# A change to a kernel

A Trainium2 kernel in raw Bass. Each change is traced through the code before it is run; then its result is given, and at the end why.

## The inputs

From the reference program:

~~~python
kernel_name = 'mk_seq_preln_d2_jaxref_r8_08bd29'
~~~

The reference program's inputs, by name, type and shape:

~~~text
L0_attn_x: float32 [4, 512, 128]
L0_attn_w_qkv: float32 [128, 384]
L0_attn_scale: float32 [16, 1, 1]
L0_attn_w_out: float32 [128, 128]
L0_attn_b_out: float32 [128]
L0_ffn_router_w: float32 [128, 16]
L0_ffn_router_b: float32 [16]
L0_ffn_w1: float32 [16, 128, 256]
L0_ffn_b1: float32 [16, 256]
L0_ffn_w2: float32 [16, 256, 128]
L0_ffn_b2: float32 [16, 128]
L1_attn_W_attn: float32 [3072, 128]
L1_attn_b_attn: float32 [3072]
L1_attn_W_proj: float32 [128, 1024]
L1_attn_b_proj: float32 [128]
L1_ffn_w_router: float32 [128, 8]
L1_ffn_w1: float32 [8, 128, 512]
L1_ffn_b1: float32 [8, 512]
L1_ffn_w2: float32 [8, 512, 128]
L1_ffn_b2: float32 [8, 128]
~~~

## The kernel

This version passes the check below. Parts that the changes do not touch are left out, as marked.

~~~python
import math
from contextlib import ExitStack
import numpy as np
import concourse.bass as bass
from concourse import mybir
F32 = mybir.dt.float32
F32R = mybir.dt.float32r
ALU = mybir.AluOpType
ACT = mybir.ActivationFunctionType
AX = mybir.AxisListType
P = 128
EPS = 1e-5
# ... lines 13 to 17 left out
def apart(eng, passed):
    eng.sem_inc(passed, 1)
def need(eng, sem, value):
    if isinstance(value, int) and value <= 0:
        return
    eng.wait_ge(sem, value)
class Steps:
    def __init__(self, eng, sem, it, per, before=0, per_trip=None):
        self.eng, self.sem, self.per, self.n = eng, sem, per, 0
        self.base = it * (per if per_trip is None else per_trip) + before
    def inc(self, ins):
        ins.then_inc(self.sem, 1)
        self.n += 1
    def wait(self, n=None):
        self.eng.wait_ge(self.sem, self.base + (self.n if n is None else n))
    def close(self):
        assert self.n == self.per, (self.n, self.per)
def build(nc, a, out):
    B, N, C = a["x"].shape
    NT = N // P
    T = B * NT
    H = 16
    D1 = a["wv1"].shape[1] // H
    TOT = P * NT * (NT + 1) // 2
    OFF = [P * i * (i + 1) // 2 for i in range(NT)]
    SLOTS = H * NT
    E0, _, I0 = a["w1_0"].shape
    E1, _, I1 = a["w1_1"].shape
    with ExitStack() as ctx:
# ... lines 47 to 50 left out
        x_tok = sb("x_tok", [P, T, C])
        ident = sb("ident", [P, P])
# ... lines 53 to 59 left out
        scale0 = sb("scale0", [P, 4])
        scale_in = sb("scale_in", [P, 4])
        bo0 = sb("bo0", [P, C])
        bo1 = sb("bo1", [P, C])
        bv1 = sb("bv1", [P, H * D1])
        bqk_in = sb("bqk_in", [P, 2, H])
        bqs = sb("bqs", [P, H])
# ... lines 67 to 73 left out
        banks = [ctx.enter_context(nc.psum_tensor(f"bank{i}", [P, 512], F32)) for i in range(8)]
# ... lines 75 to 77 left out
        passed = sem("passed")
# ... lines 79 to 85 left out
        with nc.Block() as block:
# ... lines 87 to 97 left out
            def _(pool):
# ... lines 99 to 113 left out
                c.wait()
# ... lines 115 to 117 left out
                c.wait()
                c.close()
        def attention(layer):
            L1 = layer == 1
            with ExitStack() as at:
                def sbt(name, shape, dt=F32):
                    return at.enter_context(nc.sbuf_tensor(f"{name}{layer}", shape, dt))
                def s_(name):
                    return at.enter_context(nc.semaphore(f"{name}{layer}"))
                UNITS = H if L1 else 4
                PER = H // UNITS
                NCH = H * D1 // P if L1 else 1
                VW = D1 if L1 else 32
# ... lines 131 to 136 stand in the diff
                sd = sbt("sd", [P, NT])
                rs = sbt("rs", [P, NT])
                xn = sbt("xn", [P, NT, C])
                wq = sbt("wq", [P, UNITS, P])
                wk = sbt("wk", [P, UNITS, P])
                wv = sbt("wv", [P, H * D1 if L1 else C])
                wo = sbt("wo", [P, NCH, C])
                xb_next = sbt("xb_next", [P, N])
                xb = sbt("xb", [P, N])
                q_full = sbt("q_full", [P, N])
                k_full = sbt("k_full", [P, N])
                q_hi = sbt("q_hi", [P, 2, N], F32R)
                q_lo = sbt("q_lo", [P, 2, N], F32R) if L1 else None
                k_st = sbt("k_st", [P, 2, N], F32R)
                q_head = None if L1 else sbt("q_head", [P, 2, N], F32R)
# ... lines 152 to 159 stand in the diff
                    adj = sbt("adj", [P, TOT])
                    rq_full = sbt("rq_full", [P, N])
# ... lines 162 to 169 left out
                    KEEP = max(1, int(N * 0.2)) - 1
                    PAD = -KEEP % 8
# ... lines 172 to 181 stand in the diff
                var_ready = s_("var_ready")
                root_ready = s_("root_ready")
                xn_ready = s_("xn_ready")
                n_filled = s_("n_filled")
                n_read = s_("n_read")
                xb_ready = s_("xb_ready")
                v_proj = s_("v_proj")
                v_ready = s_("v_ready")
                q_proj = s_("q_proj")
                k_proj = s_("k_proj")
                q_copied = s_("q_copied")
                k_copied = s_("k_copied")
                q_rounded = s_("q_rounded")
                k_rounded = s_("k_rounded")
                lo_ready = s_("lo_ready")
                head_ready = s_("head_ready")
# ... lines 198 to 207 stand in the diff
                rank_q = s_("rank_q")
# ... lines 209 to 265 stand in the diff
                def pe_rank_unit(pe, n, k):
                    need(pe, n_read, n * NB + k)
                    w = wq if k == 1 else wk
                    pe.matmul(n_bank[:], w[:, 0, :], xb_next[:], start=True, stop=True).then_inc(n_filled, 1)
                def pe_rank_scores(pe, n, i):
# ... lines 271 to 273 left out
                    K, rows = P * (i + 1), slice(i * P, (i + 1) * P)
# ... lines 275 to 277 left out
                def pe_decay(pe, n, i):
# ... lines 279 to 288 left out
                    mm.then_inc(n_filled, 1)
                def pe_score(pe, b, m):
                    h, i = divmod(m, NT)
                    u = h // PER
                    K = P * (i + 1)
                    dst = s_bank[m % 2][:, 0:K]
                    rows = slice(i * P, (i + 1) * P)
                    need(pe, biased, b * SLOTS + m - 1)
                    if i == 0:
                        need(pe, lo_ready, b * UNITS * LOS + LOS * (u + 1))
                    if L1:
                        pe.matmul(dst, q_hi[:, u % 2, rows], k_st[:, u % 2, 0:K], start=True, stop=False)
                        mm = pe.matmul(dst, q_lo[:, u % 2, rows], k_st[:, u % 2, 0:K], start=False, stop=True)
                    else:
                        if i == 0:
                            need(pe, head_ready, b * H + h + 1)
# ... lines 305 to 329 stand in the diff
                        mm = pe.matmul(bank[row:row + VW, i * P:(i + 1) * P],
                                       v_st[:, kb, h * VW:(h + 1) * VW],
# ... lines 332 to 348 stand in the diff
                                pe_rank_unit(pe, b + 1, 1)
                            if L1 and s == R_K:
                                pe_rank_unit(pe, b + 1, 2)
                            if L1 and R_S <= s < R_S + NT:
# ... lines 353 to 374 stand in the diff
                        pe_rank_unit(pe, 0, 1)
                        pe_rank_unit(pe, 0, 2)
                        for i in range(NT):
# ... lines 378 to 391 stand in the diff
                                           .rearrange("p a c -> p (a c)")))
                    c.wait()
                    apart(dve, passed)
                    for i in range(NT):
                        c.inc(dve.bn_aggr(mv[:, i, :], st[:, i, :]))
                    c.wait()
                    dve.tensor_scalar(ve[:], mv[:, :, 1], EPS, None, ALU.add).then_inc(var_ready, 1)
                def dve_norm2(dve, c, n):
                    need(dve, root_ready, n + 1)
                    c.inc(dve.reciprocal(rs[:], sd[:]))
                    c.wait()
                    for i in range(NT):
                        ins = dve.tensor_scalar(xn[:, i, :], x_tok[:, bass.ds(n * NT + i, 1), :]
                                                .rearrange("p a c -> p (a c)"), mv[:, i, 0:1], rs[:, i:i + 1],
                                                ALU.subtract, ALU.mult)
                    ins.then_inc(xn_ready, 1)
                NORM_STEPS = 2 * NT + 1
                def dve_relu(dve, c, n, i):
                    K = P * (i + 1)
                    need(dve, n_filled, n * NB + 4 + i)
                    dve.scalar_tensor_tensor(out=rl[:, i, 0:K], in0=n_bank[:, 0:K], scalar=0.0,
                                             in1=rneg[:, N - K:N], op0=ALU.min, op1=ALU.mult).then_inc(n_read, 1)
                    need(dve, n_read, n * NB + 4 + i)
                    dve.memset(rl[:, i, 0:1], 0.0).then_inc(relu_ready, 1)
                def dve_decay(dve, c, n, i):
                    K = P * (i + 1)
                    need(dve, n_filled, n * NB + 4 + NT + i)
                    dve.scalar_tensor_tensor(out=w0[:, i, 0:K], in0=n_bank[:, 0:K], scalar=-1.0,
                                             in1=causal[:, N - K:N], op0=ALU.mult, op1=ALU.add).then_inc(n_read, 1)
                def dve_top(dve, c, r):
                    src = w0 if r == 0 else w1
                    c.wait()
# ... lines 424 to 427 left out
                def dve_take(dve, c, r, tiles):
                    src = w0 if r == 0 else w1
                    c.wait(c.mark)
# ... lines 431 to 435 left out
                def dve_penalty(dve, c):
                    c.wait()
                    for i in range(NT):
                        K = P * (i + 1)
                        c.inc(dve.tensor_scalar(w1[:, i, 0:K], w1[:, i, 0:K], TAKEN / 2, MASKED, ALU.is_gt, ALU.mult))
                    c.wait()
# ... lines 442 to 470 stand in the diff
                    dve.tensor_copy(q_hi[:, u % 2, :], q_full[:]).then_inc(q_rounded, 1)
                def dve_bias(dve, b, m):
                    K = P * (m % NT + 1)
                    k = m % NP
                    need(dve, scores, b * SLOTS + m + 1)
                    need(dve, transposed, b * SLOTS + m - NP + 1)
                    apart(dve, passed)
# ... lines 478 to 513 stand in the diff
                                dve_decay(dve, c, b + 1, s - R_D)
                            r, part = divmod(s - R_TOP, 3)
                            if 0 <= r < ROUNDS:
# ... lines 517 to 521 left out
                                    dve_take(dve, c, r, (3,))
                                else:
# ... lines 524 to 540 stand in the diff
                            dve.memset(w0[:, i, K:K + PAD], SENTINEL).then_inc(preset, 1)
                        dve.wait_ge(preset, NT)
                    else:
# ... lines 544 to 550 stand in the diff
                    if L1:
                        for i in range(NT):
# ... lines 553 to 581 stand in the diff
                    act.activation(rq_full[:], n_bank[:], ACT.Identity, bias=bqs[:, 0:1],
                                   scale=-1.0 / math.sqrt(D1)).then_inc(n_read, 1)
                    need(act, n_read, n * NB + 2)
                    act.activation(rq_hi[:], rq_full[:], ACT.Copy).then_inc(rank_q, 1)
                def act_rank_k(act, n):
                    need(act, n_filled, n * NB + 3)
# ... lines 588 to 630 stand in the diff
                            if L1 and s == R_Q:
# ... lines 632 to 660 stand in the diff
                    need(pool, v_proj, n * NV)
                    apart(pool, passed)
                    pool.tensor_copy(xb[:], xb_next[:]).then_inc(xb_ready, 1)
# ... lines 664 to 688 left out
                def pool_head(pool, b, h):
                    need(pool, scores, b * SLOTS + (h - 1) * NT)
                    apart(pool, passed)
# ... lines 692 to 721 stand in the diff
                        for dst, name in ((wq, "wq"), (wk, "wk"), (wv, "wv"), (wo, "wo")):
                            sp.dma_start(dst[:], a[f"{name}{layer}"]).then_inc(w_loaded, 16)
                        sp.wait_ge(w_loaded, 64)
                    @block.tensor
                    def _(pe):
                        pe_program(pe)
                    @block.vector
                    def _(dve):
                        dve_program(dve)
                    @block.scalar
                    def _(act):
# ... lines 733 to 736 left out
        def experts(layer):
            E, I, TOPK = (E0, I0, 4) if layer == 0 else (E1, I1, 1)
# ... lines 739 to 742 left out
            NF = I // P
# ... lines 744 to 746 left out
            TC = T // CH
            w1d, w2d = a[f"w1_{layer}"], a[f"w2_{layer}"]
            with ExitStack() as at:
                def sbt(name, shape, dt=F32):
                    return at.enter_context(nc.sbuf_tensor(f"m{layer}_{name}", shape, dt))
                def s_(name):
                    return at.enter_context(nc.semaphore(f"m{layer}_{name}"))
# ... lines 754 to 1096 left out
    C = x.shape[-1]
    H = i["L0_attn_scale"].shape[0]
    d0 = C // H
    D1 = i["L1_attn_W_attn"].shape[0] // 3 // H
# ... lines 1101 to 1103 left out
        return np.repeat(w.T.reshape(C, H, 1, D1), 2, axis=2).reshape(C, H, 2 * D1)
# ... lines 1105 to 1107 left out
    scale = i["L0_attn_scale"].reshape(4, 4)
# ... lines 1109 to 1124 left out
        E, _, F = i[f"L{n}_ffn_w1"].shape
# ... lines 1126 to 1137 left out
~~~

## The check

Each version is built for the chip and then run in the instruction-level simulator with its race detector on. The run must end, and the outputs must be finite and agree with the reference within bounds. A version can fail by a data race, a semaphore race, a deadlock, NaN or inf, wrong values, a read of memory that it has not written, or a refusal by the build. The simulator fills memory that was never written with NaN and refuses most reads of bytes that still belong to an earlier tile.

## Change 1, to the kernel above

~~~diff
--- before.py
+++ after.py
@@ -131,6 +131,19 @@
                 AHEAD = 4
                 NP = 8
                 LOS = 2 if L1 else 4
+                TURN = 7
+                OUTS = ((3, (0, 1)), (6, (2, 3))) if L1 else ((3, (0, 1, 2, 3)),)
+                V_SLOTS = (18, 22, 26, 30, 42, 46, 50, 54) if L1 else (18, 42)
+                XB_SLOT = 54 if L1 else 40
+                NV = len(V_SLOTS)
+                NO = len(OUTS)
+                GROUP = 2 * NT if L1 else SLOTS
+                OEV = SLOTS // GROUP
+                SUMS = 2 * NT if L1 else PER * NT
+                HG = GROUP // NT
+                HR = P // HG
+                R_T, R_Q, R_K, R_S, R_D, R_TOP, R_PEN, R_ADJ = 8, 9, 10, 11, 15, 19, 58, 60
+                NB = 3 + 2 * NT if L1 else 1
                 st = sbt("st", [P, NT, 6])
                 mv = sbt("mv", [P, NT, 2])
                 ve = sbt("ve", [P, NT])
@@ -152,8 +165,10 @@
                 v_st = sbt("v_st", [P, NT, H * VW])
                 probs = sbt("probs", [P, NP, N])
                 rowmin = sbt("rowmin", [P, NP])
-                rsum = sbt("rsum", [P, NP])
-                rinv = sbt("rinv", [P, NP])
+                rsum = sbt("rsum", [P, 2 * SUMS])
+                rinv = sbt("rinv", [P, NT, HG])
+                rinv_wide = sbt("rinv_wide", [P, NT, P])
+                rb = sbt("spread_inv", [P, N])
                 pt = sbt("pt", [P, 2, N])
                 yt = sbt("yt", [P, NCH, N])
                 if L1:
@@ -172,10 +187,9 @@
                     ROUNDS = (KEEP + PAD) // 8
                 s_bank = banks[0:2]
                 t_bank = banks[2:4]
-                q_bank, k_bank = (banks[4], banks[4]) if L1 else (banks[4], banks[7])
+                turn_bank = banks[4]
                 n_bank = banks[5]
-                o_bank = [banks[6], banks[7] if L1 else banks[6]]
-                v_bank = [banks[5], banks[4]]
+                o_bank = banks[6:8] if L1 else [banks[6]]
                 w_loaded = s_("w_loaded")
                 preset = s_("preset")
                 dve_step = s_("dve_step")
@@ -198,10 +212,14 @@
                 scores = s_("scores")
                 biased = s_("biased")
                 exped = s_("exped")
-                scaled = s_("scaled")
                 transposed = s_("transposed")
-                pt_ready = s_("pt_ready")
+                pt_act = s_("pt_act")
+                pt_dve = s_("pt_dve")
                 pv_done = s_("pv_done")
+                inverted = s_("inverted")
+                widened = s_("widened")
+                spread = s_("spread")
+                spread_copied = s_("spread_copied")
                 o_ready = s_("o_ready")
                 out_proj = s_("out_proj")
                 x_ready = s_("x_ready")
@@ -209,57 +227,76 @@
                 rank_k = s_("rank_k")
                 rank_lo = s_("rank_lo")
                 relu_ready = s_("relu_ready")
-                START = {"transposed": 4, "pv_done": 2, "pt_ready": 2, "scores": 1, "o_ready": 2,
-                         "out_proj": 1, "x_ready": 1}
+                from_one = {s.name for s in (pv_done, spread, spread_copied, inverted, o_ready, out_proj, x_ready)}
                 def need(eng, sem, value):
                     if isinstance(value, int) and value <= 0:
                         return
-                    eng.wait_ge(sem, value + started.get(sem.name, 0))
-                started = {sem.name: START[n] for n, sem in (
-                    ("transposed", transposed), ("pv_done", pv_done), ("pt_ready", pt_ready),
-                    ("scores", scores), ("o_ready", o_ready), ("out_proj", out_proj), ("x_ready", x_ready))}
+                    eng.wait_ge(sem, value + (sem.name in from_one))
                 def start(eng, sems):
                     for sem in sems:
-                        eng.sem_inc(sem, started[sem.name])
-                NV = H * D1 // 512 * NT if L1 else 1
-                OEV = NCH
-                NB = 3 + 2 * NT if L1 else 1
-                XB_SLOT = 53 if L1 else 40
+                        eng.sem_inc(sem, 1)
                 def unit_at(s):
                     h, i = divmod(s, NT)
                     if i or h % PER:
                         return None
                     return h // PER + (2 if L1 else 1)
-                R_T, R_Q, R_K, R_S, R_D, R_TOP, R_PEN, R_ADJ = 2, 3, 4, 6, 10, 15, 55, 60
-                def pe_unit(pe, b, u):
+                def outs_before(b, s):
+                    return (b + s // SLOTS - 1) * NO + sum(o < s % SLOTS for o, _ in OUTS)
+                def values_before(b, s):
+                    return (b + s // SLOTS) * NV + NV // 2 + sum(v < s % SLOTS for v in V_SLOTS)
+                def copied_by_dve(m):
+                    return m % NT in () if L1 else m % NT == 3
+                def pt_wait(eng, b, m):
+                    h, i = divmod(m, NT)
+                    per = sum(copied_by_dve(j) for j in range(NT))
+                    by_dve = sum(copied_by_dve(j) for j in range(i + 1))
+                    if copied_by_dve(m):
+                        need(eng, pt_dve, (b * H + h) * per + by_dve)
+                    else:
+                        need(eng, pt_act, (b * H + h) * (NT - per) + i + 1 - by_dve)
+                def turn_free(pe, b, s):
+                    need(pe, x_ready, outs_before(b, s))
+                    need(pe, v_ready, values_before(b, s))
+                def pe_q(pe, b, u):
                     if not L1 or u % UNITS == 0:
                         need(pe, xb_ready, b + u // UNITS + 1)
-                    need(pe, q_copied, b * UNITS + u)
+                    need(pe, k_copied, b * UNITS + u)
+                    pe.matmul(turn_bank[:], wq[:, u % UNITS, :], xb[:], start=True, stop=True).then_inc(q_proj, 1)
+                def pe_k(pe, b, u):
+                    need(pe, q_copied, b * UNITS + u + 1)
+                    pe.matmul(turn_bank[:], wk[:, u % UNITS, :], xb[:], start=True, stop=True).then_inc(k_proj, 1)
+                def pe_value(pe, n, j, units):
+                    need(pe, k_copied, units)
+                    need(pe, v_ready, n * NV + j)
+                    if j < NV // 2:
+                        need(pe, n_read, n * NB + 1)
+                        src = xb_next
+                    else:
+                        need(pe, xb_ready, n + 1)
+                        src = xb
                     if L1:
-                        need(pe, k_copied, b * UNITS + u)
-                    pe.matmul(q_bank[:], wq[:, u % UNITS, :], xb[:], start=True, stop=True).then_inc(q_proj, 1)
-                    need(pe, *((q_copied, b * UNITS + u + 1) if L1 else (k_copied, b * UNITS + u)))
-                    pe.matmul(k_bank[:], wk[:, u % UNITS, :], xb[:], start=True, stop=True).then_inc(k_proj, 1)
-                def pe_values(pe, n):
-                    need(pe, xb_ready, n + 1)
-                    need(pe, n_read, (n + 1) * NB)
-                    need(pe, k_copied, n * UNITS + (2 if L1 else 1))
-                    for m in range(NV):
-                        if m >= 2:
-                            need(pe, v_ready, n * NV + m - 1)
-                        bank = v_bank[m % 2]
-                        if L1:
-                            kb, half = divmod(m, NV // NT)
-                            mm = pe.matmul(bank[:], xb[:, kb * P:(kb + 1) * P],
-                                           wv[:, half * 512:(half + 1) * 512], start=True, stop=True)
-                        else:
-                            for kb in range(NT):
-                                mm = pe.matmul(bank[:, kb * P:(kb + 1) * P], xb[:, kb * P:(kb + 1) * P],
-                                               wv[:], start=True, stop=True)
-                        mm.then_inc(v_proj, 1)
+                        half, kb = divmod(j, NT)
+                        mm = pe.matmul(turn_bank[:], src[:, kb * P:(kb + 1) * P],
+                                       wv[:, half * 512:(half + 1) * 512], start=True, stop=True)
+                    else:
+                        for kb in range(NT):
+                            mm = pe.matmul(turn_bank[:, kb * P:(kb + 1) * P], src[:, kb * P:(kb + 1) * P],
+                                           wv[:], start=True, stop=True)
+                    mm.then_inc(v_proj, 1)
+                def pe_out(pe, n, part):
+                    _, tiles = OUTS[part]
+                    need(pe, o_ready, (n + 1) * OEV)
+                    need(pe, x_ready, n * NO + part)
+                    if not (isinstance(n, int) and n == B - 1):
+                        need(pe, k_copied, n * UNITS + unit_after(SLOTS + OUTS[part][0]))
+                    for i in tiles:
+                        for ch in range(NCH):
+                            mm = pe.matmul(turn_bank[:, i * P:(i + 1) * P], yt[:, ch, i * P:(i + 1) * P],
+                                           wo[:, ch, :], start=(ch == 0), stop=(ch == NCH - 1))
+                    mm.then_inc(out_proj, 1)
                 def pe_next_x(pe, n):
                     need(pe, xn_ready, n + 1)
-                    need(pe, v_ready, n * NV)
+                    need(pe, n_read, n * NB)
                     for i in range(NT):
                         mm = pe.transpose(n_bank[:, i * P:(i + 1) * P], xn[:, i, :], ident[:])
                     mm.then_inc(n_filled, 1)
@@ -305,25 +342,35 @@
                         mm = pe.matmul(dst, q_head[:, h % 2, rows], k_st[:, u % 2, 0:K], start=True, stop=True)
                     mm.then_inc(scores, 1)
                 def pe_transpose(pe, b, s):
-                    need(pe, scaled, b * SLOTS + s + 1)
-                    need(pe, pt_ready, b * SLOTS + s - 1)
+                    need(pe, exped, b * SLOTS + s + 1)
+                    pt_wait(pe, b, s - 2)
                     for kb in range(s % NT + 1):
                         mm = pe.transpose(t_bank[s % 2][:, kb * P:(kb + 1) * P],
                                           probs[:, s % NP, kb * P:(kb + 1) * P], ident[:])
                     mm.then_inc(transposed, 1)
+                def pe_spread(pe, b, n):
+                    need(pe, widened, b * OEV + n + 1)
+                    need(pe, spread_copied, b * OEV + n)
+                    need(pe, o_ready, b * OEV + n)
+                    bank = o_bank[(n + 1) % 2] if L1 else banks[7]
+                    for i in range(NT):
+                        mm = pe.matmul(bank[:, i * P:(i + 1) * P],
+                                       rinv_wide[:, i, :], ident[:],
+                                       start=True, stop=True)
+                    mm.then_inc(spread, 1)
                 def pe_pv(pe, b, s):
-                    h, i = divmod(s, NT)
-                    need(pe, pt_ready, b * SLOTS + s + 1)
-                    if s == 0:
+                    h, i = divmod(s % SLOTS, NT)
+                    pt_wait(pe, b, s)
+                    if s % SLOTS == 0:
+                        need(pe, v_ready, (b + s // SLOTS) * NV + NV // 2)
+                    if s % SLOTS == SLOTS // 2:
                         need(pe, v_ready, (b + 1) * NV)
-                    if L1:
-                        bank, row = o_bank[h // 2 % 2], (h % 2) * D1
-                        if s % (2 * NT) == 0:
-                            need(pe, o_ready, b * OEV + s // (2 * NT) - 1)
-                    else:
-                        bank, row = o_bank[0], 32 * (h // 4)
-                        if s == 0:
-                            need(pe, o_ready, b * OEV)
+                    if s % GROUP == 0:
+                        need(pe, o_ready, b * OEV + s // GROUP - (1 if L1 else 0))
+                        if L1:
+                            need(pe, spread_copied, b * OEV + s // GROUP)
+                    bank = o_bank[s // GROUP % 2] if L1 else o_bank[0]
+                    row = (h % 2) * D1 if L1 else 32 * (h // 4)
                     for kb in range(i + 1):
                         first = kb == 0 and (L1 or (i == 0 and h % 4 == 0))
                         last = kb == i and (L1 or h % 4 == 3)
@@ -332,17 +379,9 @@
                                        pt[:, s % 2, kb * P:(kb + 1) * P],
                                        start=first, stop=last, skip_group_check=True)
                     mm.then_inc(pv_done, 1)
-                def pe_out(pe, b, last):
-                    need(pe, o_ready, (b + 1) * OEV)
-                    need(pe, v_ready, (b + (1 if last else 2)) * NV)
-                    for i in range(NT):
-                        for ch in range(NCH):
-                            mm = pe.matmul(banks[4][:, i * P:(i + 1) * P], yt[:, ch, i * P:(i + 1) * P],
-                                           wo[:, ch, :], start=(ch == 0), stop=(ch == NCH - 1))
-                    mm.then_inc(out_proj, 1)
-                def pe_body(pe, b, last):
-                    for s in range(SLOTS):
-                        if not last:
+                def pe_slots(pe, b, slots, last):
+                    for s in slots:
+                        if s < SLOTS and not last and s >= TURN:
                             if s == R_T:
                                 pe_next_x(pe, b + 1)
                             if L1 and s == R_Q:
@@ -353,22 +392,34 @@
                                 pe_rank_scores(pe, b + 1, s - R_S)
                             if L1 and R_D <= s < R_D + NT:
                                 pe_decay(pe, b + 1, s - R_D)
-                        u = unit_at(s)
-                        if u is not None and (u < UNITS or not last):
-                            if u == (1 if not L1 else 2):
-                                need(pe, x_ready, b)
-                            pe_unit(pe, b, u)
+                        for k, product in ((0, pe_q), (1, pe_k)):
+                            u = unit_at(s - k)
+                            if s >= k and u is not None and (u < UNITS or not last):
+                                if k == 0:
+                                    turn_free(pe, b, s)
+                                product(pe, b, u)
+                        if s in V_SLOTS:
+                            j = V_SLOTS.index(s)
+                            if j < NV // 2:
+                                pe_value(pe, b, j + NV // 2, b * UNITS + min(unit_after(s), UNITS if last else 99))
+                            elif not last:
+                                pe_value(pe, b + 1, j - NV // 2, b * UNITS + unit_after(s))
+                        for part, (o, _) in enumerate(OUTS):
+                            if s == SLOTS + o:
+                                pe_out(pe, b, part)
                         if s + AHEAD < SLOTS or not last:
                             pe_score(pe, b, s + AHEAD)
-                        pe_transpose(pe, b, s)
-                        if s >= 1:
+                        if 0 <= s and (s < SLOTS or not last):
+                            pe_transpose(pe, b, s)
+                        if s >= 1 and (s - 1 < SLOTS or not last):
                             pe_pv(pe, b, s - 1)
-                    pe_pv(pe, b, SLOTS - 1)
-                    if not last:
-                        pe_values(pe, b + 1)
-                    pe_out(pe, b, last)
+                        if s >= 0 and s % GROUP == GROUP - 1 and s < SLOTS:
+                            pe_spread(pe, b, s // GROUP)
+                def unit_after(s):
+                    h = s // NT
+                    return h // PER + (2 if L1 else 1) + 1
                 def pe_program(pe):
-                    start(pe, (transposed, pv_done, scores, out_proj))
+                    start(pe, (pv_done, spread, out_proj))
                     pe.wait_ge(w_loaded, 64)
                     pe_next_x(pe, 0)
                     if L1:
@@ -378,14 +429,15 @@
                             pe_rank_scores(pe, 0, i)
                         for i in range(NT):
                             pe_decay(pe, 0, i)
-                    for u in range(2 if L1 else 1):
-                        pe_unit(pe, 0, u)
-                    pe_values(pe, 0)
-                    for m in range(AHEAD):
-                        pe_score(pe, 0, m)
+                    for u in range(unit_at(0)):
+                        pe_q(pe, 0, u)
+                        pe_k(pe, 0, u)
+                    for j in range(NV // 2):
+                        pe_value(pe, 0, j, unit_at(0))
+                    pe_slots(pe, 0, range(-AHEAD, TURN), False)
                     with pe.Fori(0, B - 1) as b:
-                        pe_body(pe, b, False)
-                    pe_body(pe, B - 1, True)
+                        pe_slots(pe, b, range(TURN, SLOTS + TURN), False)
+                    pe_slots(pe, B - 1, range(TURN, SLOTS + TURN), True)
                 def dve_norm(dve, c, n):
                     for i in range(NT):
                         c.inc(dve.bn_stats(st[:, i, :], x_tok[:, bass.ds(n * NT + i, 1), :]
@@ -442,29 +494,30 @@
                     for i in range(NT):
                         blk = w1[:, i, P * i:P * (i + 1)]
                         c.inc(dve.tensor_tensor(blk, blk, notdiag[:], ALU.mult))
-                def dve_adj(dve, c):
+                def dve_adj(dve, c, n):
+                    need(dve, biased, n * SLOTS)
+                    apart(dve, passed)
                     c.wait()
                     for i in range(NT):
                         K = P * (i + 1)
                         c.inc(dve.tensor_tensor(adj[:, OFF[i]:OFF[i] + K], w1[:, i, 0:K], w0[:, i, 0:K], ALU.subtract))
                     c.wait()
                 RANK_STEPS = ROUNDS * 2 * NT + 3 * NT if L1 else 0
-                def dve_values(dve, c, n):
-                    need(dve, pv_done, n * SLOTS)
-                    for m in range(NV):
-                        need(dve, v_proj, n * NV + m + 1)
-                        bank = v_bank[m % 2]
-                        if L1:
-                            kb, half = divmod(m, NV // NT)
-                            cols = slice(half * 512, (half + 1) * 512)
-                            dve.tensor_tensor(v_st[:, kb, cols], bank[:], bv1[:, cols], ALU.add).then_inc(v_ready, 1)
-                        else:
-                            for kb in range(NT):
-                                for j in range(4):
-                                    dst = v_st[:, kb, :].rearrange("p (g j c) -> p g j c", g=4, j=4)[:, :, j, 8 * j:8 * j + 8]
-                                    src = bank[:, kb * P:(kb + 1) * P].rearrange("p (g j d) -> p g j d", g=4, j=4)[:, :, j, :]
-                                    ins = dve.tensor_copy(dst, src)
-                            ins.then_inc(v_ready, 1)
+                def dve_value(dve, n, j):
+                    half = j // (NV // 2)
+                    need(dve, pv_done, n * SLOTS - (0 if half else SLOTS // 2))
+                    need(dve, v_proj, n * NV + j + 1)
+                    if L1:
+                        kb = j % NT
+                        cols = slice(half * 512, (half + 1) * 512)
+                        dve.tensor_tensor(v_st[:, kb, cols], turn_bank[:], bv1[:, cols], ALU.add).then_inc(v_ready, 1)
+                    else:
+                        g = slice(2 * half, 2 * half + 2)
+                        for i in range(4):
+                            dst = v_st[:].rearrange("p k (g j c) -> p k g j c", g=4, j=4)[:, :, g, i, 8 * i:8 * i + 8]
+                            src = turn_bank[:].rearrange("p (k g j d) -> p k g j d", k=NT, g=4, j=4)[:, :, g, i, :]
+                            ins = dve.tensor_copy(dst, src)
+                        ins.then_inc(v_ready, 1)
                 def dve_round(dve, b, u):
                     need(dve, q_copied, b * UNITS + u + 1)
                     need(dve, scores, b * SLOTS + (u - 1) * PER * NT)
@@ -478,36 +531,73 @@
                     bias = adj[:, OFF[m % NT]:OFF[m % NT] + K] if L1 else pen0[:, N - K:N]
                     dve.tensor_tensor_reduce(probs[:, k, 0:K], s_bank[m % 2][:, 0:K], bias, 1.0, FLOOR,
                                              ALU.add, ALU.min, rowmin[:, k:k + 1]).then_inc(biased, 1)
-                def dve_scale(dve, c, b, m):
-                    K = P * (m % NT + 1)
-                    k = m % NP
-                    need(dve, exped, b * SLOTS + m + 1)
-                    if not L1 and m % NT == 0:
-                        c.inc(dve.tensor_scalar(rsum[:, k:k + 1], rsum[:, k:k + 1], 0.5, None, ALU.max))
+                def dve_copy(dve, b, s):
+                    K = P * (s % NT + 1)
+                    need(dve, transposed, b * SLOTS + s + 1)
+                    need(dve, pv_done, b * SLOTS + s - 1)
+                    dve.tensor_copy(pt[:, s % 2, 0:K], t_bank[s % 2][:, 0:K]).then_inc(pt_dve, 1)
+                def dve_invert(dve, c, b, g):
+                    need(dve, exped, b * SLOTS + (g + 1) * SUMS)
+                    src = rsum[:, (g % 2) * SUMS:(g % 2 + 1) * SUMS]
+                    if L1:
+                        need(dve, spread, b * OEV + g)
+                        dst = rinv[:]
+                    else:
+                        need(dve, spread, b * OEV)
+                        c.inc(dve.tensor_scalar(src, src, 0.5, None, ALU.max))
                         c.wait()
-                    c.inc(dve.reciprocal(rinv[:, k:k + 1], rsum[:, k:k + 1]))
+                        dst = rinv[:, :, g * PER:(g + 1) * PER]
+                    dve.reciprocal(dst, src.rearrange("p (h i) -> p i h", i=NT)).then_inc(inverted, 1)
+                    if (g + 1) * SUMS % GROUP == 0:
+                        need(dve, inverted, b * (SLOTS // SUMS) + g + 1)
+                        dve.tensor_copy(rinv_wide[:].rearrange("p i (h r) -> p i h r", r=HR),
+                                        rinv[:].unsqueeze(3).to_broadcast([P, NT, HG, HR])).then_inc(widened, 1)
+                def dve_outputs(dve, b, n):
+                    need(dve, pv_done, b * SLOTS + (n + 1) * GROUP)
+                    need(dve, spread_copied, b * OEV + n + 1)
+                    need(dve, out_proj, b * NO)
+                    dve.tensor_tensor(yt[:, n, :], o_bank[n % len(o_bank)][:], rb[:], ALU.mult).then_inc(o_ready, 1)
+                def dve_add(dve, c, n, part):
+                    _, tiles = OUTS[part]
+                    need(dve, out_proj, n * NO + part + 1)
+                    k = len(tiles)
+                    xs = x_tok[:, bass.ds(n * NT + tiles[0], k), :]
+                    o = turn_bank[:, tiles[0] * P:(tiles[-1] + 1) * P].rearrange("p (t c) -> p t c", c=C)
+                    c.inc(dve.tensor_tensor(xs, xs, o, ALU.add))
                     c.wait()
-                    dve.tensor_scalar(probs[:, k, 0:K], probs[:, k, 0:K], rinv[:, k:k + 1], None,
-                                      ALU.mult).then_inc(scaled, 1)
-                def scale_steps(first, last):
-                    return sum(1 if L1 or m % NT else 2 for m in range(first, last))
-                def dve_body(dve, c, b, last):
-                    for s in range(SLOTS):
-                        if not last:
-                            if s == 0:
-                                dve_norm(dve, c, b + 1)
-                            if s == 1:
-                                dve_norm2(dve, c, b + 1)
+                    bo = bo1 if L1 else bo0
+                    dve.tensor_tensor(xs, xs, bo[:].unsqueeze(1).to_broadcast([P, k, C]), ALU.add).then_inc(x_ready, 1)
+                def dve_slots(dve, c, b, slots, last):
+                    for s in slots:
+                        if s == TURN and not last:
+                            dve_norm(dve, c, b + 1)
                         u = unit_at(s)
-                        if u is not None and (u < UNITS or not last):
+                        if s >= 0 and u is not None and (u < UNITS or not last):
                             dve_round(dve, b, u)
+                        for part, (o, _) in enumerate(OUTS):
+                            if s == SLOTS + o:
+                                dve_add(dve, c, b, part)
                         if not last and L1 and s == R_ADJ:
-                            dve_adj(dve, c)
+                            dve_adj(dve, c, b + 1)
                         if s + AHEAD < SLOTS or not last:
                             dve_bias(dve, b, s + AHEAD)
-                        if s + 2 < SLOTS or not last:
-                            dve_scale(dve, c, b, s + 2)
-                        if not last and L1:
+                        if s == TURN and not last:
+                            dve_norm2(dve, c, b + 1)
+                        if s >= 0 and copied_by_dve(s) and (s < SLOTS or not last):
+                            dve_copy(dve, b, s)
+                        if s >= GROUP and s % GROUP == 1:
+                            dve_outputs(dve, b, s // GROUP - 1)
+                        if s in V_SLOTS:
+                            j = V_SLOTS.index(s)
+                            if j < NV // 2:
+                                dve_value(dve, b, j + NV // 2)
+                            elif not last:
+                                dve_value(dve, b + 1, j - NV // 2)
+                        if 0 <= s < SLOTS and s % SUMS == SUMS - 2:
+                            dve_invert(dve, c, b, s // SUMS)
+                        if s >= SLOTS and s % SUMS == SUMS - 2 and not last:
+                            dve_invert(dve, c, b + 1, s % SLOTS // SUMS)
+                        if not last and L1 and s >= TURN:
                             if R_S <= s < R_S + NT:
                                 dve_relu(dve, c, b + 1, s - R_S)
                             if R_D <= s < R_D + NT:
@@ -524,17 +614,8 @@
                                     dve_take(dve, c, r, (0, 1, 2))
                             if s == R_PEN:
                                 dve_penalty(dve, c)
-                    if not last:
-                        dve_values(dve, c, b + 1)
-                    need(dve, out_proj, b + 1)
-                    xs = x_tok[:, bass.ds(b * NT, NT), :]
-                    c.inc(dve.tensor_tensor(xs, xs, banks[4][:].rearrange("p (t c) -> p t c", c=C), ALU.add))
-                    c.wait()
-                    bo = bo1 if L1 else bo0
-                    dve.tensor_tensor(xs, xs, bo[:].unsqueeze(1).to_broadcast([P, NT, C]), ALU.add).then_inc(x_ready, 1)
-                    c.close()
                 def dve_program(dve):
-                    start(dve, (x_ready,))
+                    start(dve, (x_ready, o_ready, inverted))
                     if L1:
                         for i in range(NT):
                             K = P * (i + 1)
@@ -544,7 +625,7 @@
                         dve.wait_ge(x_loaded, 64)
                         dve.memset(v_st[:], 0.0).then_inc(preset, 1)
                         dve.wait_ge(preset, 1)
-                    head = NORM_STEPS + RANK_STEPS + scale_steps(0, 2)
+                    head = NORM_STEPS + RANK_STEPS
                     c = Steps(dve, dve_step, 0, head)
                     dve_norm(dve, c, 0)
                     dve_norm2(dve, c, 0)
@@ -553,29 +634,35 @@
                             dve_relu(dve, c, 0, i)
                         for i in range(NT):
                             dve_decay(dve, c, 0, i)
-                        need(dve, n_read, NB)
+                    for u in range(unit_at(0)):
+                        dve_round(dve, 0, u)
+                    for j in range(NV // 2):
+                        dve_value(dve, 0, j)
+                    if L1:
                         for r in range(ROUNDS):
                             dve_top(dve, c, r)
                             dve_take(dve, c, r, range(NT))
                         dve_penalty(dve, c)
-                        dve_adj(dve, c)
-                    for u in range(2 if L1 else 1):
-                        dve_round(dve, 0, u)
-                    dve_values(dve, c, 0)
-                    for s in range(-AHEAD, 0):
-                        dve_bias(dve, 0, s + AHEAD)
-                        if s + 2 >= 0:
-                            dve_scale(dve, c, 0, s + 2)
+                        dve_adj(dve, c, 0)
+                    dve_slots(dve, c, 0, range(-AHEAD, TURN), False)
                     c.close()
-                    per = NORM_STEPS + RANK_STEPS + scale_steps(2, SLOTS + 2) + 1
+                    tail = NO + (0 if L1 else SLOTS // SUMS)
+                    per = NORM_STEPS + RANK_STEPS + tail
+                    slots = range(TURN, SLOTS + TURN)
                     with dve.Fori(0, B - 1) as b:
-                        dve_body(dve, Steps(dve, dve_step, b, per, head), b, False)
-                    dve_body(dve, Steps(dve, dve_step, B - 1, scale_steps(2, SLOTS) + 1, head, per), B - 1, True)
+                        c = Steps(dve, dve_step, b, per, head)
+                        dve_slots(dve, c, b, slots, False)
+                        c.close()
+                    c = Steps(dve, dve_step, B - 1, tail, head, per)
+                    dve_slots(dve, c, B - 1, slots, True)
+                    c.close()
                 def act_root(act, n):
                     need(act, var_ready, n + 1)
                     act.activation(sd[:], ve[:], ACT.Sqrt).then_inc(root_ready, 1)
                 def act_next_x(act, n):
                     need(act, n_filled, n * NB + 1)
+                    need(act, v_proj, n * NV - NV // 2)
+                    need(act, xb_ready, n)
                     act.activation(xb_next[:], n_bank[:], ACT.Copy).then_inc(n_read, 1)
                 def act_rank_q(act, n):
                     need(act, n_filled, n * NB + 2)
@@ -588,43 +675,49 @@
                     act.activation(rk_full[:], n_bank[:], ACT.Identity, bias=bqk_in[:, 1, 0:1]).then_inc(n_read, 1)
                     need(act, n_read, n * NB + 3)
                     act.activation(rk_st[:], rk_full[:], ACT.Copy).then_inc(rank_k, 1)
-                def act_unit(act, b, u):
+                def act_q(act, b, u):
                     g = b * UNITS + u
                     need(act, q_proj, g + 1)
                     need(act, lo_ready, g * LOS)
                     if L1:
-                        act.activation(q_full[:], q_bank[:], ACT.Identity, bias=bqs[:, u % UNITS:u % UNITS + 1],
+                        act.activation(q_full[:], turn_bank[:], ACT.Identity, bias=bqs[:, u % UNITS:u % UNITS + 1],
                                        scale=-1.0 / math.sqrt(D1)).then_inc(q_copied, 1)
-                        need(act, k_proj, g + 1)
-                        act.activation(k_full[:], k_bank[:], ACT.Identity,
+                    else:
+                        act.activation(q_full[:], turn_bank[:], ACT.Copy,
+                                       scale=scale0[:, u % UNITS:u % UNITS + 1]).then_inc(q_copied, 1)
+                def act_k(act, b, u):
+                    g = b * UNITS + u
+                    need(act, k_proj, g + 1)
+                    if L1:
+                        act.activation(k_full[:], turn_bank[:], ACT.Identity,
                                        bias=bqk_in[:, 1, u % UNITS:u % UNITS + 1]).then_inc(k_copied, 1)
                     else:
-                        act.activation(q_full[:], q_bank[:], ACT.Copy,
-                                       scale=scale0[:, u % UNITS:u % UNITS + 1]).then_inc(q_copied, 1)
-                        need(act, k_proj, g + 1)
-                        act.activation(k_full[:], k_bank[:], ACT.Copy).then_inc(k_copied, 1)
+                        act.activation(k_full[:], turn_bank[:], ACT.Copy).then_inc(k_copied, 1)
                     need(act, k_copied, g + 1)
                     need(act, scores, b * SLOTS + (u - 1) * PER * NT)
                     act.activation(k_st[:, u % 2, :], k_full[:], ACT.Copy).then_inc(k_rounded, 1)
                 def act_exp(act, b, m):
                     K = P * (m % NT + 1)
-                    k = m % NP
+                    k, r = m % NP, m % (2 * SUMS)
                     need(act, biased, b * SLOTS + m + 1)
+                    if m % SUMS == 0:
+                        need(act, inverted, b * (SLOTS // SUMS) + m // SUMS - 1)
                     act.activation(probs[:, k, 0:K], probs[:, k, 0:K], ACT.Exp, bias=rowmin[:, k:k + 1],
-                                   scale=-1.0, accum_out=rsum[:, k:k + 1]).then_inc(exped, 1)
-                def act_evacuate(act, b, s):
+                                   scale=-1.0, accum_out=rsum[:, r:r + 1]).then_inc(exped, 1)
+                def act_copy(act, b, s):
                     K = P * (s % NT + 1)
                     need(act, transposed, b * SLOTS + s + 1)
                     need(act, pv_done, b * SLOTS + s - 1)
-                    act.activation(pt[:, s % 2, 0:K], t_bank[s % 2][:, 0:K], ACT.Copy).then_inc(pt_ready, 1)
-                def act_outputs(act, b, n):
-                    need(act, pv_done, b * SLOTS + (n + 1) * (SLOTS // OEV))
-                    need(act, out_proj, b)
-                    act.activation(yt[:, n, :], o_bank[n % 2][:], ACT.Copy).then_inc(o_ready, 1)
-                def act_body(act, b, last):
-                    for s in range(SLOTS):
-                        if not last:
-                            if s == 1:
+                    act.activation(pt[:, s % 2, 0:K], t_bank[s % 2][:, 0:K], ACT.Copy).then_inc(pt_act, 1)
+                def act_spread(act, b, n):
+                    need(act, spread, b * OEV + n + 1)
+                    need(act, o_ready, b * OEV + n)
+                    bank = o_bank[(n + 1) % 2] if L1 else banks[7]
+                    act.activation(rb[:], bank[:], ACT.Copy).then_inc(spread_copied, 1)
+                def act_slots(act, b, slots, last):
+                    for s in slots:
+                        if not last and s >= TURN:
+                            if s == TURN:
                                 act_root(act, b + 1)
                             if s == R_T:
                                 act_next_x(act, b + 1)
@@ -632,29 +725,30 @@
                                 act_rank_q(act, b + 1)
                             if L1 and s == R_K:
                                 act_rank_k(act, b + 1)
-                        u = unit_at(s)
-                        if u is not None and (u < UNITS or not last):
-                            act_unit(act, b, u)
-                        if s + 3 < SLOTS or not last:
+                        for k, step in ((0, act_q), (1, act_k)):
+                            u = unit_at(s - k)
+                            if s >= k and u is not None and (u < UNITS or not last):
+                                step(act, b, u)
+                        if s + 3 >= 0 and (s + 3 < SLOTS or not last):
                             act_exp(act, b, s + 3)
-                        act_evacuate(act, b, s)
-                        if s >= 2 and (s - 1) % (SLOTS // OEV) == 0:
-                            act_outputs(act, b, (s - 1) // (SLOTS // OEV) - 1)
-                    act_outputs(act, b, OEV - 1)
+                        if s >= 0 and not copied_by_dve(s) and (s < SLOTS or not last):
+                            act_copy(act, b, s)
+                        if s >= 0 and s % GROUP == GROUP - 1 and s < SLOTS:
+                            act_spread(act, b, s // GROUP)
                 def act_program(act):
-                    start(act, (pt_ready, o_ready))
+                    start(act, (spread_copied,))
                     act_root(act, 0)
                     act_next_x(act, 0)
                     if L1:
                         act_rank_q(act, 0)
                         act_rank_k(act, 0)
-                    for u in range(2 if L1 else 1):
-                        act_unit(act, 0, u)
-                    for m in range(3):
-                        act_exp(act, 0, m)
+                    for u in range(unit_at(0)):
+                        act_q(act, 0, u)
+                        act_k(act, 0, u)
+                    act_slots(act, 0, range(-AHEAD, TURN), False)
                     with act.Fori(0, B - 1) as b:
-                        act_body(act, b, False)
-                    act_body(act, B - 1, True)
+                        act_slots(act, b, range(TURN, SLOTS + TURN), False)
+                    act_slots(act, B - 1, range(TURN, SLOTS + TURN), True)
                 def pool_xb(pool, n):
                     need(pool, n_read, n * NB + 1)
                     need(pool, k_proj, n * UNITS)
@@ -692,30 +786,31 @@
                     pool.tensor_scalar(q_head[:, h % 2, :], q_hi[:, h // PER % 2, :].bitcast(F32),
                                        headrow[:, h % PER:h % PER + 1], None, ALU.mult).then_inc(head_ready, 1)
                     need(pool, head_ready, b * H + h + 1)
-                def pool_body(pool, b, last):
-                    for s in range(SLOTS):
-                        if not last:
+                def pool_slots(pool, b, slots, last):
+                    for s in slots:
+                        if not last and s >= TURN:
                             if L1 and s == R_K:
                                 pool_rank_lo(pool, b + 1)
                             if s == XB_SLOT:
                                 pool_xb(pool, b + 1)
                         u = unit_at(s)
-                        if u is not None and (u < UNITS or not last):
+                        if s >= 0 and u is not None and (u < UNITS or not last):
                             pool_unit(pool, b, u)
-                        if not L1 and s % NT == 1 and (s // NT + 2 < H or not last):
+                        if not L1 and s >= 0 and s % NT == 1 and (s // NT + 2 < H or not last):
                             pool_head(pool, b, s // NT + 2)
                 def pool_program(pool):
                     pool_xb(pool, 0)
                     if L1:
                         pool_rank_lo(pool, 0)
-                    for u in range(2 if L1 else 1):
+                    for u in range(unit_at(0)):
                         pool_unit(pool, 0, u)
                     if not L1:
                         pool_head(pool, 0, 0)
                         pool_head(pool, 0, 1)
+                    pool_slots(pool, 0, range(0, TURN), False)
                     with pool.Fori(0, B - 1) as b:
-                        pool_body(pool, b, False)
-                    pool_body(pool, B - 1, True)
+                        pool_slots(pool, b, range(TURN, SLOTS + TURN), False)
+                    pool_slots(pool, B - 1, range(TURN, SLOTS + TURN), True)
                 with nc.Block() as block:
                     @block.sync
                     def _(sp):
~~~

### Trace

1. Hunks in order.
- Constants: TURN, OUTS, V_SLOTS, NV, NO, GROUP, SUMS and new rank slots.
- Buffers: `rsum` [P,2*SUMS], `rinv` [P,NT,HG], `rinv_wide`, `rb`.
- Banks: q, k, values and output projection all share `turn_bank` = banks[4]. Layer 0 spreads through banks[7].
- Semaphores: `scaled` and `pt_ready` go; `pt_act`, `pt_dve`, `inverted`, `widened`, `spread`, `spread_copied` come; `from_one` replaces `started`.
- PE: `pe_q`, `pe_k`, `pe_value`, `pe_out`, `turn_free`, `pe_spread`, `pe_slots`.
- DVE: `dve_value`, `dve_copy`, `dve_invert`, `dve_outputs`, `dve_add`, `dve_slots`, new step counts.
- ACT: `act_q`, `act_k`, `act_copy`, `act_spread`, and `act_exp` into wider `rsum`. Pool: `pool_slots`.

2. Numbers. The bank width and `range(512)` halves give N=512, NT=4, C=128, SLOTS=64. Layer 1: D1=64, UNITS=16, PER=1, NV=8, NO=2, GROUP=8, SUMS=8, OEV=8, HG=2, HR=64. Layer 0: UNITS=4, PER=4, NV=2, NO=1, GROUP=64, SUMS=16, OEV=1, HG=16, HR=8.

3. Does each offset of one have its starter? PE starts `pv_done, spread, out_proj`, DVE starts `x_ready, o_ready, inverted`, and ACT starts `spread_copied`. Those are the seven in `from_one`, each started by the engine that later increments it.

4. Are the new buffers written before use? In `dve_invert`, layer 1 at g=0 runs at slot 6 and waits for `exped` 8. `act_exp` at slot 4 issues m=7, from `dve_bias` at slot 3. The reciprocal reads 8 sums and fills `rinv` [P,4,2]. The wide copy follows `need(dve, inverted, ...)`. Layer 0 fills four heads at a time at slots 14, 30, 46, 62 and widens only when (g+1)*16%64 is 0, so all 16 heads are present. Operand shapes match: `rinv_wide` viewed as [P,4,HG,HR] against the broadcast.

5. Can `rinv` be overwritten early? Layer 1, g=1 at slot 14 waits `spread` b*8+1 (plus one), which `pe_spread` gives at slot 7. `rb` is overwritten after `need(act, o_ready, b * OEV + n)`, the output that read it. In `pe_pv`, group s=8 writes o_bank[1], where spread 0 was put, and waits `spread_copied` b*8+1. The ordering chain holds.

6. Is `v_st` protected? Columns 0:512 of image b+1 are written at slots 42 to 54 after `pv_done` (b+1)*64-32, that is, heads 0 to 7. Columns 512: of image b are written at slots 18 to 30 after `pv_done` b*64. PV waits `v_ready` b*8+4 at s=0 and (b+1)*8 at s=32. Layer 0's rearranged copy has shape [P,4,2,8] on both sides, and heads 0 to 7 match `g` 0:2.

7. Is `xb_next` reused safely? `act_next_x(b+1)` at slot 8 waits `v_proj` b*NV+NV/2 (the first-half values of image b) and `xb_ready` b+1. `pool_xb(b+1)` at slot 54 waits for `k_proj` and `v_proj` of image b. Values j>=NV/2 read `xb` before that. Both closed.

8. Does `pe_out` keep off the units in `turn_bank`? Layer 1, part 0 at slot 67: `unit_after(67)` = 16+3 = 19, while units 0..18 are issued by slot 65. Part 1 at 70: 20, unit 19 is issued at 68 and 69. Layer 0: 6, unit 5 issued at 64 and 65. Each count is reachable in loop trips, and the last image skips this wait.

9. Now `turn_free` before every `pe_q` in `pe_slots`: `need(pe, v_ready, values_before(b, s))`, with `return (b + s // SLOTS) * NV + NV // 2 + sum(v < s % SLOTS for v in V_SLOTS)`. What does DVE deliver? The prologue gives `range(NV // 2)`, 4 in layer 1. A loop trip gives four at slots 18, 22, 26, 30 and four of b+1 at 42, 46, 50, 54, so 8. First trip b=0, s=8: 4, present. s=20: 5, present. s=44: 4+5 = 9, satisfied by slot 42's value of image 1. s=64: 8+4 = 12, and the trip ends at 12. Loop trips are consistent.

10. Is the last image consistent as well? There, `elif not last:` drops slots 42 to 54 on both PE and DVE. Before the last call the total is 4+8(B-1). Slots 18 to 30 bring it to 8(B-1)+8 = 8B, and the printed code increments `v_ready` nowhere else. But `pe_q` still runs for `u < UNITS`: at s=44, h=11, i=0, `unit_at` gives 13, below 16. `values_before(B-1, 44)` = 8(B-1)+4+5 = 8B+1, because 42 is below 44 and counts. `pe_value` caps its own count with `min(..., UNITS if last else 99)`, but `values_before` takes no `last`. `v_ready` is not in `from_one`, so no starter adds one. PE therefore waits for 8B+1 against a ceiling of 8B.

11. Can another engine raise it? `dve_value` is the only printed incrementer, and each call follows a `v_proj` that PE would have to issue. ACT at slot 44 waits for `q_proj` of unit 13, which PE never issues, and DVE soon lacks scores. The later units at s=48 and s=52 would ask for 8B+2 and 8B+3. `x_ready` in the same call is fine: `outs_before` = (B-2)*2+2 = 2(B-1), delivered.

12. Does layer 0 hang first? Last-image units are at s=16 and s=32: `values_before` is 2(B-1)+1 and 2(B-1)+2, and DVE reaches 2B at slot 18. s=48 gives u=4, skipped. Layer 0 passes this point.

13. Other counts. DVE steps: layer 0 tail is 1+4, with four clamps and one add; layer 1 tail is 2, with two adds, so `c.close()` agrees. `dve_adj` waits `biased` (b+1)*64 at slot 60, after the bias for m=63 at slot 59; reachable. `pt_wait` in layer 0: three ACT copies and one DVE copy per head, giving (b*H+h)*3+i+1, consistent. Space: additions are about 4 KiB per partition; a total cannot be formed from the printed lines.

14. Weighing. The unreachable wait in layer 1's last image is met on every schedule and for every B. Nothing found earlier gives a race, an illegal operand or an unwritten read. The forecast is that the run stops with PE waiting on `v_ready` before unit 13's q product.

Verdict before the run: it deadlocks (chance of passing: 3 in 100).

### Result

The version deadlocked.

~~~text
DeadlockException: Deadlock detected!
simulate(): machine quiescent with 6 timeline(s) still parked — deadlock:
  The program has branches, so an instruction said to be still to come may never run.
  Core 0: PE is stuck at I-8488 (EventSemaphore, just before kernel.py:264): v_ready1 (Sem177) is 32 and must be >= 33. Everything found on this core that adds to it has run; DVE I-10238 (TensorTensor, kernel.py:513) is the last in program order.
  Core 0: PL is stuck at I-12013 (TensorTensor, kernel.py:772): q_rounded1 (Sem182) is 61 and must be >= 62. DVE I-10320 (TensorCopy, kernel.py:524) would add 1, but comes 1 instruction after I-10319, where DVE is stuck; 2 more instructions would add to it.
  Core 0: ACT is stuck at I-11529 (EventSemaphore, just before kernel.py:683): q_proj1 (Sem178) is 61 and must be >= 62. PE I-8489 (Matmult, kernel.py:264) would add 1, but comes 1 instruction after I-8488, where PE is stuck; 2 more instructions would add to it.
  Core 0: DVE is stuck at I-10319 (EventSemaphore, just before kernel.py:524): q_copied1 (Sem180) is 61 and must be >= 62. ACT I-11530 (Activation, kernel.py:683) would add 1, but comes 1 instruction after I-11529, where ACT is stuck; 2 more instructions would add to it.
  Core 0: SP is stuck at I-12042 (EventSemaphore, just before kernel.py:1153): barrier_Pool_Activation_PE_DVE_SP_release (Sem97) is 0 and must be >= 1. PL I-12045 (EventSemaphore, just before kernel.py:1145) would add 4, but comes 14 instructions after I-12013, where PL is stuck; 2 more instructions would add to it.
~~~

## Trying a fix

Step 10 found this fault. PE's line has `v_ready1` at 32, needing 33: with B = 4 these are its 8B and 8B+1, before unit 13. A repair can cap `turn_free`'s count at `B * NV`; that one place also mends s=48 and s=52.

~~~diff
--- before.py
+++ after.py
@@ -257,5 +257,6 @@
                 def turn_free(pe, b, s):
                     need(pe, x_ready, outs_before(b, s))
-                    need(pe, v_ready, values_before(b, s))
+                    values = values_before(b, s)
+                    need(pe, v_ready, min(values, B * NV) if isinstance(b, int) else values)
                 def pe_q(pe, b, u):
                     if not L1 or u % UNITS == 0:
~~~

The cap turns 33 and the later 34 into 32, which has been reached, and all value products made by then have left `turn_bank`. Loop trips keep their counts, since `b` is no `int` there; the prologue stays below the cap. In layer 0 the last image never exceeds 2B. The tail of layer 1, slots 44 to 70 of the last image, has never run, so a hidden race or wrong value there is the remaining risk; its printed counts close. Chance of passing: 86 in 100.

The patched version passed the check.

The run confirms that the cap ends the deadlock and that the tail of the last image passes in the simulator; the patched version was not run on a chip. The patch cures the fault and adds no ordering: `Fori` trips keep their counts, and in the last image only the counts above `B * NV` change, down to that number. The forecast's "the later 34" is short: s=48 asked for 34 and s=52 for 35, both now 32. The cap, with its test of `b`, could equally stand in the return of `values_before`.

## Why change 1 failed

The deciding rule comes from the code and the message: a wait must not ask for more than the increments its program issues. Before the change, `pe_unit` did not wait on `v_ready` at all, and `pe_out` took `last` and chose its count by `(b + (1 if last else 2)) * NV`, so nothing asked for values of an image that does not exist.

A chip would hang too: the wait is unsatisfiable, which the Trainium skill's page on debugging hangs names as a usual cause.

The trace in hindsight. The forecast of a deadlock was right. Steps 9 and 10 decided it. Step 12's claim that layer 0 passes is borne out by the message's semaphore names ending in 1, and the patched version passed whole.

Step 2 is false in "`range(512)` halves": the code has `wv[:, half * 512:(half + 1) * 512]`; N=512 is unharmed.

Step 10 is false in "`pe_value` caps its own count": `pe_value` only waits for the `units` it is given, and the `min(unit_after(s), UNITS if last else 99)` stands in its caller, `pe_slots`. The finding that `values_before` has no such cap is unharmed.

Step 11 is false in "DVE soon lacks scores": at slot 44 `dve_round` waits first on `q_copied`, and that is where the message shows DVE held. Its doubt about another incrementer is settled: everything found that adds to `v_ready1` has run.

Step 13 left the space total open; the build went through.

To carry over. When waits are computed by a function that counts scheduled slots, and a final peeled pass skips some of those slots, evaluate the function for the final pass and compare it with the increments that pass really issues.
